# A change to a kernel

A Trainium2 kernel in raw Bass. Each change is traced through the code before it is run; then its result is given, and at the end why.

## The inputs

From the reference program:

~~~python
kernel_name = 'mk_audio_tower_d1_tok_audfeat512_r4_936d05'
~~~

The reference program's inputs, by name, type and shape:

~~~text
x: float32 [64, 32, 250]
L0_tok_W_ve: float32 [128, 32]
L0_tok_b_ve: float32 [128]
L0_tok_W_lin: float32 [128, 128]
L0_tok_b_lin: float32 [128]
L0_attn_w_qkv: float32 [384, 128]
L0_attn_w_out: float32 [128, 128]
L0_attn_b_out: float32 [128]
L0_ffn_attn_w: float32 [128, 1]
L0_ffn_attn_b: float32 [1]
L0_ffn_gate_w: float32 [128, 8]
L0_ffn_gate_b: float32 [8]
L0_ffn_w1: float32 [8, 128, 512]
L0_ffn_b1: float32 [8, 512]
L0_ffn_w2: float32 [8, 512, 128]
L0_ffn_b2: float32 [8, 128]
~~~

## The kernel

This version passes the check below. Parts that the changes do not touch are left out, as marked.

~~~python
import math
from contextlib import ExitStack
import numpy as np
import concourse.bass as bass
from concourse import mybir
F32 = mybir.dt.float32
BF16 = mybir.dt.bfloat16
U32 = mybir.dt.uint32
ALU = mybir.AluOpType
ACT = mybir.ActivationFunctionType
AX_X = mybir.AxisListType.X
B, C, T = 64, 32, 250
D = 128
NH, HD = 8, 16
E, HID, TOPK = 8, 512, 2
P = 125
NT = T // P
U = 4
L = 8
HC = HID // D
VW = HD + 1
RING = 4
H_RING = 4
PIECE = 2 * D
ALPHA = 0.1
LAMBDA = -math.log(0.9)
Q_SCALE = 1.0 / (math.sqrt(HD) * LAMBDA)
EPS = 1e-5
ROWS_DOT, ROWS_MAX = 3 * HD, 96
ROW_K, ROW_1, ROW_M = ROWS_MAX, ROWS_MAX + 1, ROWS_MAX + 2
ROWS_ALL = ROWS_MAX + 4
HG = 4
CG = D // HG
ROWS_X = 3 * C
ROWS_IN = ROWS_X + 4
def bf16_pairs(a):
    return np.ascontiguousarray((np.ascontiguousarray(a).view(np.uint32) >> 16).astype(np.uint16)).view(np.float32)
def constants():
    k = np.arange(P)[:, None]
    q = np.arange(P)[None, :]
    ident = np.eye(D, dtype=np.float32)
    diag = np.zeros((D, NT, P), np.float32)
    diag[:P, 0] = np.maximum(k - q, 0)
    diag[:P, 1] = np.maximum(q - k, 0)
    qrows = np.zeros((D, T), np.float32)
    krows = np.zeros((D, T), np.float32)
    krows[ROW_K, :P] = -np.arange(P)
    qrows[ROW_K] = 1
    krows[ROW_1, :P] = 1
    qrows[ROW_1] = np.arange(T)
    krows[ROW_M:ROW_M + 2] = -1
    m = np.arange(D)
    same = np.equal.outer(m % U, m % U) / np.float32(D)
    own = np.equal.outer(m % U, np.arange(U)).astype(np.float32)
    parts = np.zeros((D, 4), np.float32)
    parts[:2 * C, 0] = parts[[ROWS_X, ROWS_X + 3], 0] = 1
    parts[2 * C:ROWS_X, 1] = parts[ROWS_X + 1, 1] = parts[ROWS_X + 2, 2] = 1
    parts[ROWS_X:ROWS_X + 3, 3] = 1
    tables = (ident, same.astype(np.float32), own, parts)
    rows = np.stack([np.tile(qrows, (1, NH)), np.tile(krows, (1, NH))], axis=1)[ROWS_DOT:ROWS_ALL]
    return (np.ascontiguousarray(np.concatenate(tables, axis=1)),
            bf16_pairs(np.concatenate([ident, diag.reshape(D, -1)], axis=1)),
            bf16_pairs(rows.reshape(ROWS_ALL - ROWS_DOT, -1)), bf16_pairs(np.repeat(parts[ROWS_X:ROWS_IN, 3:], 2 * U * T, axis=1)))
class Row:
    def __init__(self, first, u):
        self.first, self.u = first, u
    def plus(self, k):
        carry, u = divmod(self.u + k, L)
        return Row(self.first + L * carry if carry else self.first, u)
    @property
    def slot(self):
        return self.u % RING
    @property
    def group(self):
        return self.first // U + self.u // U
    @property
    def static(self):
        return isinstance(self.first, int)
    def count(self, each=1, upto=None):
        upto = each if upto is None else upto
        return self.first * each + (self.u * each + upto)
    @property
    def index(self):
        return self.first + self.u if self.u or self.static else self.first
    @property
    def exists(self):
        return not self.static or 0 <= self.first + self.u < B
    def after(self, k):
        return not self.static or self.first + self.u - k >= 0
def run_pipeline(iteration):
    for i in range(-3, B + 2):
        iteration(Row(0, 0).plus(i))
def dma_count(row, each):
    return row.first * (16 * each // RING) + 16 * each * (row.u // RING + 1)
def begins_group(row):
    return row.exists and row.u % U == 0
def attention_phase(nc, h_rows, ws, fills, biases, xt_all, sg_all, identf, attn_b_col, gate_b_row, consts, consts16,
                    stack_rows, ones_rows, x, W_ve,
                    W_lin_T, b_ve, b_lin, w_qkv_T, w_out_T, b_out, attn_w, attn_b, gate_w, gate_b, w1, b1, w2, b2):
    with ExitStack() as ctx:
        def sb(name, shape, dt=F32):
            return ctx.enter_context(nc.sbuf_tensor(name, shape, dt))
        def sem(name):
            return ctx.enter_context(nc.semaphore(name))
        def bank(name):
            return ctx.enter_context(nc.psum_tensor(name, [D, 512], F32))
# ... lines 107 to 110 left out
        ps_qk = bank("ps_qk")
        ps_o = bank("ps_o")
        ps_tail = bank("ps_tail")
        bf_consts = sb("bf_consts", [D, D + NT * P], BF16)
        identb = bf_consts[:, 0:D]
        diag = bf_consts[:, D:].rearrange("p (a t) -> p a t", a=NT)
        stacks = sb("stacks", [D, RING, 2, NH, T], BF16)
        x_raw = sb("x_raw", [D, T])
        x_diff = sb("x_diff", [D, T])
        x_left = sb("x_left", [D, T])
        xs = sb("xs", [D, 2, T])
        keep = sb("keep", [D, 1])
        starts = sb("starts", [D, 2])
        spread_x, spread_g, spread_0 = sb("spread_x", [D, D]), sb("spread_g", [D, 1]), sb("spread_0", [D, 1])
        own = sb("own", [D, U])
        y_q = sb("y_q", [D, T])
        ve1, rs1 = sb("ve1", [D, NT * U]), sb("rs1", [D, NT * U])
        rs_wide = sb("rs_wide", [D, NT, D])
        xh = sb("xh", [D, 2, T])
        xq = sb("xq", [D, 2, 2, T], BF16)
        xe = sb("xe", [D, 2, T], BF16)
        xq_rows = sb("xq_rows", [D, 2, U, T], BF16)
        xe_rows = sb("xe_rows", [D, 2, U, T], BF16)
        w_in = sb("w_in", [D, 4, D], BF16)
        w_out = sb("w_out", [D, D])
        wrf = sb("wrf", [D, 1 + E])
        wrh = sb("wrh", [D, 1 + E], BF16)
        wrl = sb("wrl", [D, 1 + E], BF16)
        power = sb("power", [D, NT * U])
        zero = sb("zero", [D, 1])
        wf = sb("wf", [D, 2 * HID])
        h_all = sb("h_all", [D, L, NT * D])
        st2 = sb("st2", [D, NT, 6])
        mv2 = sb("mv2", [D, NT, 2])
        ve2 = sb("ve2", [D, 2, NT])
        rs2 = sb("rs2", [D, 2, NT])
        xn2 = sb("xn2", [D, NT, D])
        parts = sb("parts", [D, 4, T], BF16)
        v_sb = sb("v_sb", [D, RING, NT, NH, VW])
        mx = sb("mx", [D, NH * NT])
        mxp = sb("mxp", [D, 2, NH * NT], BF16)
        mxt = sb("mxt", [2 * NH * NT, P], BF16)
        pt = sb("pt", [D, NH, NT, T])
        o_sb = sb("o_sb", [D, 2, T])
        o_rec = sb("o_rec", [D, NT, NH])
        o_n = sb("o_n", [D, NT, NH, HD])
        ot = sb("ot", [D, T])
        spare = xt_all[:, B - 8:B, :, :].rearrange("p b a t -> p (b a t)").bitcast(F32)
        const = spare[:, 0:D + U + 4]
        same = const[:, 0:D]
        part_rows = [const[:, D + U + i:D + U + i + 1] for i in range(3)]
        later = [spare[:, D + U + 4:], pt[:].rearrange("p h a t -> p (h a t)")]
        def take(which, shape, dt=F32):
            n = math.prod(shape)
            words = n if dt is F32 else n // 2
            here, later[which] = later[which][:, 0:words], later[which][:, words:]
            here = here if dt is F32 else here.bitcast(dt)
            return here.rearrange("p (a d) -> p a d", a=shape[0]) if len(shape) == 2 else here
        w_linT, b_ve_wide, b_lin_row, b_out_row = (take(0, [D]) for _ in range(4))
        w_qkv = take(0, [3 * D])
        w_ve_wide = take(1, [D])
        b_ve_col, warm = sb("b_ve_col", [D, 1]), sb("warm", [D, 1])
        emb = take(1, [2, D])
        emb_sum = sb("emb_sum", [D, 2])
        emb_c, emb_t, emb_x = take(1, [2, D]), take(1, [2, D]), take(1, [D])
        w_raw, w_rest = take(1, [4, D]), take(1, [4, D])
        w_part = [take(1, [4, D], BF16) for _ in range(3)]
        w_two = [take(1, [4, D], BF16) for _ in range(2)]
        s_const, s_ident, s_x = sem("consts_loaded"), sem("identity_loaded"), sem("x_loaded")
        s_w, s_b = sem("embedding_weights_loaded"), sem("embedding_biases_loaded")
        s_rows, s_bf = [sem(f"stack_rows_loaded{i}") for i in range(RING)], sem("bf16_consts_loaded")
        s_ones, s_wq = sem("ones_loaded"), sem("qkv_weights_loaded")
        s_router, s_bias = sem("router_biases_loaded"), sem("expert_biases_loaded")
        s_wf, s_ws = sem("expert_weights_loaded"), sem("expert_weights_split")
        s_spill = [sem(f"h_row_in_dram{i}") for i in range(L)]
        s_stack = [sem(f"stack_in_place{i}") for i in range(RING)]
        s_mrow = [sem(f"max_rows_in_place{i}") for i in range(RING)]
        s_prep, s_pv, s_pw = sem("prepared_vector"), sem("prepared_pool"), sem("weight_products")
        s_wd, s_wr = sem("weights_by_vector"), sem("router_weights")
        s_wv, s_wo = sem("weights_ready"), sem("other_weights_loaded")
        s_diff, s_scan, s_smooth = sem("x_diff_made"), sem("x_scans"), sem("x_smoothed")
        s_ends = sem("x_ends")
        (s_gx, s_y, s_var, s_ve1, s_rp1, s_rw, s_rb, s_xh, s_xqh, s_xql, s_xe) = (sem(n) for n in (
            "spread_product", "spread_terms", "variance", "variance_out", "rstd1", "rstd1_wide", "rstd1_turned", "x_normed",
            "x_normed_hi", "x_normed_lo", "x_parts"))
        s_xqr = [sem(f"x_normed_rows{i}") for i in range(2)]
        s_xer = [sem(f"x_parts_rows{i}") for i in range(2)]
        (s_qk, s_qkh, s_qkl, s_v, s_vsb) = (sem(n) for n in ("qk_product", "qk_hi", "qk_lo", "v_product", "v_out"))
        (s_s, s_max, s_mh, s_ml, s_mt, s_mr, s_st, s_exp, s_pvp) = (sem(n) for n in (
            "scores", "score_max", "max_hi", "max_lo", "max_turned", "max_rows", "scores_t",
            "exp_done", "pv_product"))
        (s_oev, s_oq, s_rec, s_on, s_ot, s_otb, s_prj, s_h2, s_st2, s_ag2, s_ve2, s_rp2, s_rs2, s_xn2,
         s_x2t, s_x2h, s_x2l, s_sg, s_sgo) = (sem(n) for n in (
            "o_out", "o_by_token", "recip", "o_normed", "o_turned", "o_turned_out", "o_projected",
            "h2_made", "stats2", "aggr2", "var2", "power2", "rstd2", "norm2", "norm2_turned",
            "norm2_hi", "norm2_lo", "router_product", "router_out"))
        def head(which, row, h, rows, lo, n):
            return stacks[0:rows, row.slot, which, h, lo:lo + n]
        def x_group(group):
            return x.rearrange("(g q) c t -> g c q t", q=U)[group]
        def wide(a, n=NT):
            return a.rearrange("p (o d) -> p o d", o=1).broadcast_to([a.shape[0], n, a.shape[1]])
        block = ctx.enter_context(nc.Block())
        @block.sync
        def _(sp):
            sp.dma_start(w_ve_wide[:].rearrange("p (q c) -> p q c", q=U),
                         W_ve.rearrange("d (o c) -> d o c", o=1).broadcast_to([D, U, C])).then_inc(s_w, 16)
            sp.dma_start(w_linT[:], W_lin_T).then_inc(s_w, 16)
            sp.dma_start(x_raw[:], x_group(0)).then_inc(s_x, 16)
            sp.dma_start(b_ve_col[:], b_ve.rearrange("(d o) -> d o", o=1)).then_inc(s_b, 16)
            sp.dma_start(b_lin_row[:], b_lin.partition_broadcast(D)).then_inc(s_b, 16)
            sp.dma_start(identf[:], consts[:, 0:D]).then_inc(s_ident, 16)
            sp.dma_start(const, consts[:, D:]).then_inc(s_const, 16)
            sp.dma_start(own[:], consts[:, 2 * D:2 * D + U]).then_inc(s_const, 16)
            sp.dma_start(w_qkv[:], w_qkv_T).then_inc(s_wq, 16)
            sp.dma_start(b_out_row[:], b_out.partition_broadcast(D)).then_inc(s_wq, 16)
            def max_rows(row):
                sp.wait_ge(s_mr, row.count())
                sp.dma_start(stacks[ROW_M:ROW_M + 2, row.slot, 0, :, :].rearrange("r h (t p) -> r (h t) p", t=NT),
                             mxt[:]).then_inc(s_mrow[row.slot], 16)
            def fill(r):
                sp.dma_start(stacks[ROWS_DOT:ROWS_ALL, r, :, :, :].rearrange("p w h t -> p (w h t)").bitcast(F32),
                             stack_rows).then_inc(s_rows[r], 16)
            def stack(row):
                sp.wait_ge(s_qkh, row.count())
                for which, to, part in ((0, 1, 1), (0, 2, 1), (1, 0, 2), (1, 1, 2)):
                    sp.dma_start(stacks[to * HD:(to + 1) * HD, row.slot, which, :, :],
                                 parts[:, part, :]).then_inc(s_stack[row.slot], 16)
                sp.wait_ge(s_qkl, row.count())
                for which, to, part in ((0, 0, 0), (1, 2, 3)):
                    sp.dma_start(stacks[to * HD:(to + 1) * HD, row.slot, which, :, :],
                                 parts[:, part, :]).then_inc(s_stack[row.slot], 16)
            def next_x(group):
                sp.wait_ge(s_diff, group)
                sp.dma_start(x_raw[:], x_group(group)).then_inc(s_x, 16)
            def normed_rows(group):
                sp.wait_ge(s_xqh, group + 1)
                if group >= 2:
                    sp.wait_ge(s_v, U * (group - 1))
                to = xq_rows[:, group % 2, :, :]
                for n in (0, 2):
                    sp.dma_start(to[n * C:(n + 1) * C], xq[:, 0, 0, :]).then_inc(s_xqr[group % 2], 16)
                sp.dma_start(to[ROWS_X:ROWS_X + 3], xq[0:3 * U, 0, 1, :]).then_inc(s_xqr[group % 2], 16)
                sp.wait_ge(s_xql, group + 1)
                sp.dma_start(to[C:2 * C], xq[:, 1, 0, :]).then_inc(s_xqr[group % 2], 16)
                sp.dma_start(to[ROWS_X + 3:ROWS_IN], xq[0:U, 1, 1, :]).then_inc(s_xqr[group % 2], 16)
            def parts_of_x_rows(group):
                sp.wait_ge(s_xe, 2 * (group + 1))
                if group >= 2:
                    sp.wait_ge(s_prj, U * (group - 1))
                to = xe_rows[:, group % 2, :, :]
                for n, part in enumerate((0, 1, 0)):
                    sp.dma_start(to[n * C:(n + 1) * C], xe[:, part, :]).then_inc(s_xer[group % 2], 16)
            def spill(row):
                sp.wait_ge(s_h2, row.count())
                sp.dma_start(h_rows[row.index], h_all[0:P, row.u, :]).then_inc(s_spill[row.u], 16)
            def load_expert(e):
                if not isinstance(e, int) or e > 0:
                    sp.wait_ge(s_ws, 8 * e)
                sp.dma_start(wf[:, 0:HID], w1[e]).then_inc(s_wf, 16)
                sp.dma_start(wf[:, HID:].rearrange("p (c o) -> p c o", c=HC),
                             w2[e].rearrange("(c p) o -> p c o", p=D)).then_inc(s_wf, 16)
# ... lines 273 to 309 left out
        def _(pool):
# ... lines 311 to 313 left out
            def differences(group):
                pool.wait_ge(s_x, group * 16 + 16)
                if group > 0:
                    pool.wait_ge(s_smooth, group * 2)
                pool.tensor_tensor(x_diff[:, 1:T], x_raw[:, 1:T], x_raw[:, 0:T - 1], ALU.subtract).then_inc(s_diff, 1)
            def both_averages(group):
                pool.wait_ge(s_scan, group * 2 + 2)
                pool.wait_ge(s_ends, group * 3 + 3)
                if group > 0:
                    pool.wait_ge(s_xh, group)
                    pool.wait_ge(s_xe, 2 * group)
                pool.tensor_tensor(xs[:, 0, :], x_left[:], x_diff[:], ALU.add).then_inc(s_smooth, 1)
                pool.wait_ge(s_smooth, group * 2 + 1)
                pool.memset(x_diff[:, 0:1], 0.0).then_inc(s_smooth, 1)
            def deviation_of_inputs(group):
                pool.wait_ge(s_ve1, group + 1)
                if group > 0:
                    pool.wait_ge(s_rw, group)
                pool.tensor_tensor(rs1[0:P, :], ve1[0:P, :], power[0:P, :], ALU.pow).then_inc(s_rp1, 1)
            def normed_low(group):
                pool.wait_ge(s_xqh, group + 1)
                pool.tensor_tensor(xq[:, 1, :, :], xh[:], xq[:, 0, :, :], ALU.subtract).then_inc(s_xql, 1)
            def parts_of_x(group):
                pool.wait_ge(s_smooth, group * 2 + 1)
                if group > 0:
                    pool.wait_ge(s_xer[(group - 1) % 2], 48 * ((group - 1) // 2 + 1))
                pool.tensor_tensor(xe[:, 0, :], xs[:, 0, :], zero[:].broadcast_to([D, T]), ALU.add).then_inc(s_xe, 1)
                pool.wait_ge(s_xe, group * 2 + 1)
                pool.tensor_tensor(xe[:, 1, :], xs[:, 0, :], xe[:, 0, :], ALU.subtract).then_inc(s_xe, 1)
            def deviation(row):
                pool.wait_ge(s_ve2, row.count(2))
                pool.tensor_tensor(rs2[0:P, 0, :], ve2[0:P, 0, :], power[0:P, 0:NT], ALU.pow).then_inc(s_rp2, 1)
                pool.wait_ge(s_rp2, row.count())
                pool.tensor_tensor(rs2[0:P, 1, :], ve2[0:P, 1, :], rs2[0:P, 0, :], ALU.mult).then_inc(s_rs2, 1)
            def split_piece(e, j):
                pool.wait_ge(s_wf, e * 32 + 32)
                of = slice(j * PIECE, (j + 1) * PIECE)
                pool.tensor_tensor(ws[:, e, 0, of], wf[:, of], zero[:].broadcast_to([D, PIECE]), ALU.add).then_inc(s_ws, 1)
                pool.wait_ge(s_ws, e * 8 + (2 * j + 1))
                pool.tensor_tensor(ws[:, e, 1, of], wf[:, of], ws[:, e, 0, of], ALU.subtract).then_inc(s_ws, 1)
            pool.memset(v_sb[:], 1.0).then_inc(s_pv, 1)
            pool.memset(fills[0], 1.0).then_inc(s_pv, 1)
            pool.wait_ge(s_prep, 3)
            pool.wait_ge(s_pv, 5)
            differences(0)
# ... lines 359 to 382 left out
        def _(act):
            act.wait_ge(s_prep, 1)
            act.activation(warm[:], keep[:], ACT.Exp)
            def rstd_wide(group):
                act.wait_ge(s_rp1, group + 1)
                if group > 0:
                    act.wait_ge(s_rb, group)
                of = rs1[0:P, :].rearrange("p (t o u) -> p t o u", t=NT, o=1).broadcast_to([P, NT, C, U])
                act.copy(rs_wide[0:P, :, :].rearrange("p t (c u) -> p t c u", u=U), of).then_inc(s_rw, 1)
            def normed_high(group):
                act.wait_ge(s_xh, group + 1)
                if group > 0:
                    act.wait_ge(s_xqr[(group - 1) % 2], 80 * ((group - 1) // 2 + 1))
                act.copy(xq[:, 0, :, :], xh[:]).then_inc(s_xqh, 1)
            act.wait_ge(s_pw, 3)
            act.copy(emb_x[:].rearrange("p (c u) -> p c u", u=U),
                     ps_in[:, 2 * D:3 * D].rearrange("p (u c) -> p c u", u=U)).then_inc(s_wv, 1)
            act.copy(emb_t[:].rearrange("p a d -> p (a d)"), ps_in[:, 2 * D:4 * D]).then_inc(s_wv, 1)
            act.wait_ge(s_pw, 5)
            act.mul(w_raw[0:ROWS_X, 0, :], ps_tail[0:ROWS_X, 0:D], Q_SCALE).then_inc(s_wv, 1)
            act.copy(w_raw[0:ROWS_X, 1:3, :].rearrange("p a d -> p (a d)"), ps_tail[0:ROWS_X, D:3 * D]).then_inc(s_wv, 1)
            act.wait_ge(s_pw, 6)
            act.mul(w_raw[ROWS_X:D, 0, :], ps_o[ROWS_X:D, 0:D], Q_SCALE).then_inc(s_wv, 1)
            act.copy(w_raw[ROWS_X:D, 1:3, :].rearrange("p a d -> p (a d)"), ps_o[ROWS_X:D, D:3 * D]).then_inc(s_wv, 1)
            rstd_wide(0)
            normed_high(0)
            act.wait_ge(s_pv, 4)
            def normed(row):
                act.wait_ge(s_rs2, row.count())
                if row.after(1):
                    act.wait_ge(s_x2t, row.plus(-1).count())
                for t in range(NT):
                    act.activation(xn2[0:P, t, :], h_all[0:P, row.u, t * D:(t + 1) * D], ACT.Identity,
                                   bias=rs2[0:P, 1, t:t + 1], scale=rs2[0:P, 0, t:t + 1]).then_inc(s_xn2, 1)
            def h2_out(row):
                act.wait_ge(s_prj, row.count())
                if row.after(L):
                    act.wait_ge(s_spill[row.u], 16 * (row.first // L))
                act.copy(h_all[0:P, row.u, :], ps_tail[0:P, 0:NT * D]).then_inc(s_h2, 1)
            def qk_hi(row):
                act.wait_ge(s_qk, row.count())
                if row.after(1):
                    act.wait_ge(s_stack[row.plus(-1).slot], dma_count(row.plus(-1), 6))
                act.copy(parts[:, 1:3, :], ps_qk[:, 0:2 * T].rearrange("p (a t) -> p a t", a=2)).then_inc(s_qkh, 1)
            def v_out(row):
                act.wait_ge(s_v, row.count())
                act.copy(v_sb[0:P, row.slot, :, :, 0:HD],
                         ps_tail[0:P, 0:NT * D].rearrange("p (t h d) -> p t h d", t=NT, h=NH)).then_inc(s_vsb, 1)
            def exps(row, h):
                act.wait_ge(s_st, row.count(NH, h + 1))
                if h % HG == 0 and row.after(1):
                    act.wait_ge(s_pvp, row.plus(-1).count(2, h // HG + 1))
                act.activation(pt[0:P, h, :, :].rearrange("p a t -> p (a t)"),
                               ps_st[h % 2][0:P, 0:NT * T], ACT.Exp, scale=LAMBDA).then_inc(s_exp, 1)
            def max_out(row):
                act.wait_ge(s_mt, row.count())
                if row.after(1):
                    act.wait_ge(s_mrow[row.plus(-1).slot], dma_count(row.plus(-1), 1))
                act.copy(mxt[:], ps_max[0:2 * NH * NT, :]).then_inc(s_mr, 1)
            def o_out(row, g):
                act.wait_ge(s_pvp, row.count(2, g + 1))
                if row.after(1):
                    act.wait_ge(s_oq, row.plus(-1).count())
                act.copy(o_sb[:, g, :], ps_o[:, 0:T]).then_inc(s_oev, 1)
            def o_turned_out(row):
                act.wait_ge(s_ot, row.count())
                if row.after(1):
                    act.wait_ge(s_prj, row.plus(-1).count())
                act.copy(ot[:], ps_tail[:, 0:T]).then_inc(s_otb, 1)
            def norm2_hi(row):
                act.wait_ge(s_x2t, row.count())
                act.copy(xt_all[:, row.index, 0, :], ps_qk[:, 0:T]).then_inc(s_x2h, 1)
            def iteration(i):
                ahead, new, nxt, old, done = (i.plus(k) for k in (6, 3, 1, -1, -2))
                for h in range(NH):
                    if i.exists:
                        exps(i, h)
                    if h == 0 and new.exists:
                        qk_hi(new)
                    if h == 2 and old.exists:
                        o_out(old, 1)
                    if h == 2 and new.exists:
                        v_out(new)
                    if h == 3 and nxt.exists:
                        max_out(nxt)
                    if h == 3 and done.exists:
                        normed(done)
                    if h == 4 and done.exists:
                        norm2_hi(done)
                    if h == 4 and begins_group(ahead) and ahead.group > 0:
                        rstd_wide(ahead.group)
                    if h == 5 and old.exists:
                        o_turned_out(old)
                    if h == 5 and i.exists:
                        o_out(i, 0)
                    if h == 7 and begins_group(ahead) and ahead.group > 0:
                        normed_high(ahead.group)
                    if h == 7 and old.exists:
                        h2_out(old)
            run_pipeline(iteration)
        @block.vector
        def _(dve):
            dve.memset(keep[:], 1.0 - ALPHA).then_inc(s_prep, 1)
            dve.memset(x_diff[:, 0:1], 0.0).then_inc(s_prep, 1)
            dve.memset(ps_o[:, 0:T], 0.0).then_inc(s_prep, 1)
            kept = keep[:].broadcast_to([D, T - 1])
            def ends(group):
                dve.wait_ge(s_diff, group + 1)
                if group > 0:
                    dve.wait_ge(s_smooth, group * 2)
                dve.tensor_scalar(starts[:], x_diff[:, 0:T:T - 1], 1.0 / ALPHA, None, ALU.mult).then_inc(s_ends, 1)
            def average_forward(group):
                dve.wait_ge(s_ends, group * 3 + 1)
                dve.tensor_tensor_scan(x_left[:, 1:T], kept, x_diff[:, 1:T], starts[:, 0:1],
                                       ALU.mult, ALU.add).then_inc(s_scan, 1)
                dve.tensor_copy(x_left[:, 0:1], starts[:, 0:1]).then_inc(s_ends, 1)
            def average_backward(group):
                dve.wait_ge(s_scan, group * 2 + 1)
                dve.tensor_tensor_scan(x_diff[:, T - 2::-1], kept, x_diff[:, T - 2::-1], starts[:, 1:2],
                                       ALU.mult, ALU.add).then_inc(s_scan, 1)
                dve.tensor_copy(x_diff[:, T - 1:T], starts[:, 1:2]).then_inc(s_ends, 1)
            def spread_terms(group):
                dve.wait_ge(s_gx, group + 1)
                if group > 0:
                    dve.wait_ge(s_var, group)
                dve.scalar_tensor_tensor(y_q[:], ps_in[:, 0:T], spread_g[:, 0:1], xs[:, 0, :], ALU.add,
                                         ALU.mult).then_inc(s_y, 1)
            def variance_out(group):
                dve.wait_ge(s_var, group + 1)
                if group > 0:
                    dve.wait_ge(s_rp1, group)
                dve.tensor_scalar(ve1[0:P, :], ps_in[0:P, 2 * D:2 * D + NT * U], spread_0[0:P, 0:1], None,
                                  ALU.add).then_inc(s_ve1, 1)
            def normed_inputs(group):
                dve.wait_ge(s_rb, group + 1)
                if group > 0:
                    dve.wait_ge(s_xql, group)
                dve.tensor_tensor(xh[:], xs[:], wide(ps_in[:, 0:T]), ALU.mult).then_inc(s_xh, 1)
            dve.memset(b_ve_wide[:], 0.0).then_inc(s_prep, 1)
            dve.wait_ge(s_prep, 4)
            dve.wait_ge(s_b, 16 * 2)
            dve.tensor_scalar(b_ve_wide[:], b_ve_wide[:], b_ve_col[:, 0:1], None, ALU.add).then_inc(s_wv, 1)
# ... lines 525 to 567 left out
            def score_max(row, h):
                dve.wait_ge(s_s, row.count(NH, h + 1))
                if h == 0 and row.after(1):
                    dve.wait_ge(s_ml, row.plus(-1).count())
                dve.tensor_reduce(mx[0:P, h * NT:(h + 1) * NT],
                                  ps_s[h % 2][0:P, 0:NT * T].rearrange("p (a t) -> p a t", a=NT),
                                  AX_X, ALU.max).then_inc(s_max, 1)
            def max_parts(row):
                dve.wait_ge(s_max, row.count(NH))
                if row.after(1):
                    dve.wait_ge(s_mt, row.plus(-1).count())
                dve.tensor_copy(mxp[0:P, 0, :], mx[0:P, :]).then_inc(s_mh, 1)
                dve.wait_ge(s_mh, row.count())
                dve.tensor_tensor(mxp[0:P, 1, :], mx[0:P, :], mxp[0:P, 0, :], ALU.subtract).then_inc(s_ml, 1)
            def stats(row, src, st, s_stat):
                for t in range(NT):
                    dve.bn_stats(st[0:P, t, :], src(t)).then_inc(s_stat, 1)
            def aggregate(row, st, mv, ve, s_agg, s_var):
                for t in range(NT):
                    dve.bn_aggr(mv[0:P, t, :], st[0:P, t, :]).then_inc(s_agg, 1)
                dve.wait_ge(s_agg, row.count(NT))
                dve.tensor_scalar(ve[0:P, 0, :], mv[0:P, :, 1], EPS, None, ALU.add).then_inc(s_var, 1)
                dve.tensor_scalar(ve[0:P, 1, :], mv[0:P, :, 0], -1.0, None, ALU.mult).then_inc(s_var, 1)
            def low(row, dst, psum, hi, s_hi, s_lo):
                dve.wait_ge(s_hi, row.count())
                dve.tensor_tensor(dst, psum, hi, ALU.subtract).then_inc(s_lo, 1)
            def o_normed(row):
                dve.wait_ge(s_oq, row.count())
                o = ps_tail[0:P, :].rearrange("p (t h d) -> p t h d", t=NT, h=NH)
                dve.reciprocal(o_rec[0:P, :, :], o[:, :, :, HD]).then_inc(s_rec, 1)
                dve.wait_ge(s_rec, row.count())
                rec = o_rec[0:P, :, :].rearrange("p t (h o) -> p t h o", o=1).broadcast_to([P, NT, NH, HD])
                dve.tensor_tensor(o_n[0:P, :, :, :], o[:, :, :, 0:HD], rec, ALU.mult).then_inc(s_on, 1)
            def router_out(row):
                dve.wait_ge(s_sg, row.count())
                dve.tensor_copy(sg_all[0:P, row.index, :, :].rearrange("p t e -> p (t e)"),
                                ps_o[0:P, 0:NT * (1 + E)]).then_inc(s_sgo, 1)
            def iteration(i):
                scan, ahead, new, mid, nxt, old, done = (i.plus(k) for k in (7, 6, 3, 2, 1, -1, -2))
                scans = begins_group(scan) and scan.group > 0
                begins = begins_group(ahead) and ahead.group > 0
                for h in range(NH):
                    row, g = (nxt, NH - 1) if h == 0 else (mid, h - 1)
                    if row.exists:
                        score_max(row, g)
# ... lines 613 to 629 left out
                    if h == 3 and scans:
                        average_forward(scan.group)
                    if h == 4 and old.exists:
                        o_normed(old)
                    if h == 4 and scans:
                        average_backward(scan.group)
# ... lines 636 to 644 left out
        def _(pe):
# ... lines 646 to 660 left out
            def spread_product(group):
                pe.wait_ge(s_smooth, group * 2 + 1)
                if group > 0:
                    pe.wait_ge(s_xh, group)
                pe.matmul(ps_in[:, 0:T], spread_x[:], xs[:, 0, :], start=True, stop=True).then_inc(s_gx, 1)
            def variance(group):
                pe.wait_ge(s_y, group + 1)
                for t in range(NT):
                    last = pe.matmul(ps_in[0:P, 2 * D + t * U:2 * D + (t + 1) * U], y_q[:, t * P:(t + 1) * P], own[:],
                                     start=True, stop=True)
                last.then_inc(s_var, 1)
            def turn_rstd(group, max_out):
                pe.wait_ge(s_rw, group + 1)
                if max_out is not None:
                    pe.wait_ge(s_mr, max_out.count())
                turn(ps_in, lambda t: rs_wide[0:P, t, :]).then_inc(s_rb, 1)
            def turn(dst, src):
                for t in range(NT):
                    last = pe.transpose(dst[:, t * P:(t + 1) * P], src(t), identf[0:P, 0:P])
                return last
            def qk(row):
                if row.u % U == 0:
                    pe.wait_ge(s_xqr[row.group % 2], 80 * (row.group // 2 + 1))
                if row.after(6):
                    pe.wait_ge(s_x2l, row.plus(-6).count())
                elif row.after(1):
                    pe.wait_ge(s_qkl, row.plus(-1).count())
                for a in range(2):
                    last = pe.matmul(ps_qk[:, a * T:(a + 1) * T], w_in[0:ROWS_IN, a, :],
                                     xq_rows[0:ROWS_IN, row.group % 2, row.u % U, :], start=True, stop=True)
                last.then_inc(s_qk, 1)
            def values(row):
                if row.after(5):
                    pe.wait_ge(s_h2, row.plus(-5).count())
                elif row.after(1):
                    pe.wait_ge(s_vsb, row.plus(-1).count())
                for t in range(NT):
                    last = pe.matmul(ps_tail[0:P, t * D:(t + 1) * D],
                                     xq_rows[0:ROWS_IN, row.group % 2, row.u % U, t * P:(t + 1) * P],
                                     w_in[0:ROWS_IN, 2, :], start=True, stop=True)
                last.then_inc(s_v, 1)
            pe.wait_ge(s_wd, 6)
            pe.wait_ge(s_const, 32)
            spread_product(0)
            pe.wait_ge(s_prep, 4)
            pe.matmul(ps_o[:, 0:3 * D], emb_t[:, 1, :], w_qkv[:], start=True, stop=True).then_inc(s_pw, 1)
            variance(0)
            turn_rstd(0, None)
            pe.wait_ge(s_wd, 15)
            def scores(row, h):
                if h == 0:
                    if not row.after(RING):
                        pe.wait_ge(s_rows[row.slot], 16)
                    pe.wait_ge(s_stack[row.slot], dma_count(row, 6))
                if h >= 2 or row.after(1):
                    pe.wait_ge(s_max, row.count(NH, h - 1))
                for t in range(NT):
                    last = pe.matmul(ps_s[h % 2][0:P, t * T:(t + 1) * T], head(0, row, h, ROWS_MAX, t * P, P),
                                     head(1, row, h, ROWS_MAX, 0, T), start=True, stop=True)
                last.then_inc(s_s, 1)
            def turn_max(row):
                pe.wait_ge(s_ml, row.count())
                if row.after(1):
                    pe.wait_ge(s_mr, row.plus(-1).count())
                else:
                    pe.wait_ge(s_bf, 16)
                ahead, past = row.plus(5), row.plus(4)
                if begins_group(ahead):
                    pe.wait_ge(s_ve1, ahead.group + 1)
                elif begins_group(past):
                    pe.wait_ge(s_xh, past.group + 1)
                pe.transpose(ps_max[0:2 * NH * NT, :], mxp[0:P, :, :].rearrange("p a h -> p (a h)"),
                             identb[0:P, 0:P]).then_inc(s_mt, 1)
            def scores_t(row, h):
                if h == 0:
                    pe.wait_ge(s_mrow[row.slot], dma_count(row, 1))
                if h >= 2 or row.after(1):
                    pe.wait_ge(s_exp, row.count(NH, h - 1))
                for t in range(NT):
                    dst = ps_st[h % 2][0:P, t * T:(t + 1) * T]
                    pe.matmul(dst, head(1, row, h, ROWS_ALL, t * P, P), head(0, row, h, ROWS_ALL, 0, T),
                              start=True, stop=True)
                    last = pe.matmul(dst[:, t * P:(t + 1) * P], identb[0:P, 0:P], diag[0:P, t, :],
                                     start=False, stop=True, skip_group_check=True)
                last.then_inc(s_st, 1)
            def weigh(row, g):
                pe.wait_ge(s_exp, row.count(NH, HG * (g + 1)))
                if g == 0:
                    pe.wait_ge(s_vsb, row.count())
                    if row.after(1):
                        pe.wait_ge(s_oev, row.plus(-1).count(2))
                elif row.after(2):
                    pe.wait_ge(s_sgo, row.plus(-2).count())
                else:
                    pe.wait_ge(s_oev, row.count(2, 1))
                for k in range(NT):
                    for j in range(HG):
                        last = pe.matmul(ps_o[CG * j:CG * j + VW, 0:T],
                                         v_sb[0:P, row.slot, k, HG * g + j, :], pt[0:P, HG * g + j, k, :],
                                         start=(k == 0), stop=(k == NT - 1))
                last.then_inc(s_pvp, 1)
            def turn_to_tokens(row):
                if row.plus(4).exists:
                    pe.wait_ge(s_vsb, row.plus(4).count())
                else:
                    pe.wait_ge(s_h2, row.plus(-1).count())
                pe.wait_ge(s_oev, row.count(2))
                for t in range(NT):
                    for g in range(2):
                        last = pe.transpose(ps_tail[0:P, (2 * t + g) * D:(2 * t + g + 1) * D],
                                            o_sb[:, g, t * P:(t + 1) * P], identf[:])
                last.then_inc(s_oq, 1)
            def turn_o(row):
                pe.wait_ge(s_on, row.count())
                turn(ps_tail, lambda t: o_n[0:P, t, :, :].rearrange("p h d -> p (h d)")).then_inc(s_ot, 1)
            def project(row):
                pe.wait_ge(s_otb, row.count())
                if row.u % U == 0:
                    pe.wait_ge(s_xer[row.group % 2], 48 * (row.group // 2 + 1))
                if not row.after(1):
                    pe.wait_ge(s_ones, 16)
                    pe.wait_ge(s_wo, 16 * 3)
                for t in range(NT):
                    dst = ps_tail[0:P, t * D:(t + 1) * D]
                    pe.matmul(dst, ot[:, t * P:(t + 1) * P], w_out[:], start=True, stop=False)
                    last = pe.matmul(dst, xe_rows[0:ROWS_IN, row.group % 2, row.u % U, t * P:(t + 1) * P],
                                     w_in[0:ROWS_IN, 3, :], start=False, stop=True)
                last.then_inc(s_prj, 1)
            def turn_norm2(row):
                if row.plus(5).exists:
                    pe.wait_ge(s_qkl, row.plus(5).count())
                pe.wait_ge(s_xn2, row.count(NT))
                turn(ps_qk, lambda t: xn2[0:P, t, :]).then_inc(s_x2t, 1)
            def router(row):
                if row.plus(2).exists:
                    pe.wait_ge(s_oev, row.plus(2).count(2, 1))
                else:
                    pe.wait_ge(s_sgo, row.plus(-1).count())
                pe.wait_ge(s_x2l, row.count())
                if not row.after(1):
                    pe.wait_ge(s_wr, 2)
                for t in range(NT):
                    dst = ps_o[0:P, t * (1 + E):(t + 1) * (1 + E)]
                    for n, (part, w) in enumerate(((0, wrh), (0, wrl), (1, wrh))):
                        last = pe.matmul(dst, xt_all[:, row.index, part, t * P:(t + 1) * P], w[:],
                                         start=(n == 0), stop=(n == 2))
                last.then_inc(s_sg, 1)
            def iteration(i):
                ahead, new, mid, nxt, old, done = (i.plus(k) for k in (6, 3, 2, 1, -1, -2))
                begins = begins_group(ahead) and ahead.group > 0
                for h in range(NH):
                    if i.exists:
                        scores_t(i, h)
                    row, g = (nxt, NH - 1) if h == 0 else (mid, h - 1)
                    if row.exists:
                        scores(row, g)
                    if h == 0 and new.exists:
                        qk(new)
                    if h == 0 and begins:
                        spread_product(ahead.group)
                    if h == 1 and old.exists:
                        weigh(old, 1)
                    if h == 1 and begins:
                        variance(ahead.group)
                    if h == 2 and new.exists:
                        values(new)
                    if h == 2 and nxt.exists:
                        turn_max(nxt)
                    if h == 4 and old.exists:
                        turn_to_tokens(old)
                    if h == 4 and i.exists:
                        weigh(i, 0)
                    if h == 4 and done.exists:
                        turn_norm2(done)
                    if h == 5 and old.exists:
                        turn_o(old)
                    if h == 5 and begins:
                        turn_rstd(ahead.group, nxt if nxt.exists else None)
                    if h == 7 and old.exists:
                        project(old)
                    if h == 7 and done.exists:
                        router(done)
            run_pipeline(iteration)
def experts_phase(nc, h_rows, ws, fills, biases, xt_all, sg_all, identf, attn_b_col, gate_b_row, out):
    with ExitStack() as ctx:
        def sb(name, shape, dt=F32):
            return ctx.enter_context(nc.sbuf_tensor(name, shape, dt))
        def sem(name):
            return ctx.enter_context(nc.semaphore(name))
        def bank(name):
            return ctx.enter_context(nc.psum_tensor(name, [D, 512], F32))
        ps_h = [bank(f"ps_h{i}") for i in range(4)]
        ps_e = [bank(f"ps_e{i}") for i in range(2)]
        ps_y = bank("ps_y")
        ps_r = bank("ps_r")
        ones, iota = fills
        b1f, b2f = biases
        h_ring = sb("h_ring", [D, H_RING, NT * D])
        small = sb("small", [B, 16])
        tok_wt = sb("tok_wt", [D, NT, B])
        logit_raw = sb("logit_raw", [B, E])
        logit = sb("logit", [B, E])
        gate_e = sb("gate_e", [B, E])
        gate = sb("gate", [B, E])
        top = sb("top", [B, 8])
# ... lines 866 to 894 left out
        def _(sp):
            def load_row(b):
                sp.dma_start(h_ring[0:P, b % H_RING, :], h_rows[b]).then_inc(s_hrow[b % H_RING], 16)
            for b in range(H_RING):
                load_row(b)
            sp.wait_ge(s_rv, 15)
            sp.dma_start(chosen[:], top_i[:, 0:TOPK]).then_inc(s_idx, 16)
            for b in range(B):
                sp.wait_ge(s_o, b + 1)
                sp.dma_start(out[b].rearrange("(t p) d -> p t d", p=P),
                             out_sb[0:P, :].rearrange("p (t d) -> p t d", t=NT)).then_inc(s_w_out, 16)
                if b + H_RING < B:
                    load_row(b + H_RING)
            sp.wait_ge(s_w_out, 16 * B)
        @block.gpsimd
        def _(pool):
            pool.memset(small[:, 8:9], 0.0).then_inc(s_zero, 1)
        @block.scalar
        def _(act):
            act.wait_ge(s_rv, 2)
            act.activation(tok_e, tok, ACT.Exp, bias=small[:, 0:1], accum_out=small[:, 1:2]).then_inc(s_ra, 1)
            act.wait_ge(s_rv, 8)
            act.activation(gate_e[:], logit[:], ACT.Exp, bias=small[:, 3:4], accum_out=small[:, 4:5]).then_inc(s_ra, 1)
            act.wait_ge(s_zero, 1)
            act.activation(small[:, 10:11], small[:, 8:9], ACT.Gelu)
            def hidden(b, k, s):
                if b > 0:
                    act.wait_ge(s_hl, s - 1)
                for half in range(2):
                    act.wait_ge(s_h, s * 2 + half + 1)
                    for j in range(2):
                        c = 2 * half + j
                        last = act.activation(hid[:, k, c, :], ps_h[2 * k + half][:, j * T:(j + 1) * T], ACT.Gelu,
                                              bias=b1_sel[:, c, k, b:b + 1])
                    last.then_inc(s_hid, 1)
            def output(b, k, s):
                act.wait_ge(s_e, s + 1)
                if b > 0:
                    act.wait_ge(s_y, s - 1)
                act.activation(eo[:, k, :], ps_e[k][:, 0:T], ACT.Gelu, bias=b2_sel[:, k, b:b + 1]).then_inc(s_eo, 1)
            act.wait_ge(s_rv, 18)
            run_rows(hidden, output)
        @block.vector
        def _(dve):
# ... lines 939 to 987 left out
            def hidden(b, k, s):
                dve.wait_ge(s_hid, s * 2 + 2)
                if b > 0:
                    dve.wait_ge(s_e, s - 1)
                dve.tensor_copy(hid_h[:, k, :, :], hid[:, k, :, :]).then_inc(s_hh, 1)
                dve.wait_ge(s_hh, s + 1)
                dve.tensor_tensor(hid_l[:, k, :, :], hid[:, k, :, :], hid_h[:, k, :, :], ALU.subtract).then_inc(s_hl, 1)
            def output(b, k, s):
                dve.wait_ge(s_eo, s + 1)
                if k == 0:
                    if b > 0:
                        dve.wait_ge(s_y, s)
                    dve.tensor_scalar(y0[:], eo[:, 0, :], weight_bc[:, 0, b:b + 1], None, ALU.mult).then_inc(s_y, 1)
                    return
                dve.wait_ge(s_y, s)
                if b > 0:
# ... lines 1004 to 1006 left out
            def finish(b):
                dve.wait_ge(s_yt, b + 1)
                dve.wait_ge(s_hrow[b % H_RING], 16 * (b // H_RING + 1))
                if b > 0:
                    dve.wait_ge(s_w_out, 16 * b)
                dve.tensor_tensor(out_sb[0:P, :], ps_y[0:P, 0:NT * D], h_ring[0:P, b % H_RING, :], ALU.add).then_inc(s_o, 1)
            run_rows(hidden, output, finish)
        @block.tensor
        def _(pe):
# ... lines 1016 to 1041 left out
            def load_choices(b):
                return nc.values_load_multi_w_load_instructions(
                    chosen[0:1, b * TOPK:(b + 2) * TOPK], engines=[mybir.EngineType.PE], min_val=0, max_val=E - 1,
                    skip_runtime_bounds_check_because="they are max_index's places among E columns")[1]
# ... lines 1046 to 1056 left out
            def output(b, k, s, e):
                pe.wait_ge(s_hl, s + 1)
                if b > 0:
                    pe.wait_ge(s_eo, s - 1)
                for c in range(HC):
                    for n, (wp, part) in enumerate(((0, hid_h), (0, hid_l), (1, hid_h))):
                        last = pe.matmul(ps_e[k][:, 0:T], ws[:, e, wp, HID + c * D:HID + (c + 1) * D], part[:, k, c, :],
                                         start=(c == 0 and n == 0), stop=(c == HC - 1 and n == 2))
                last.then_inc(s_e, 1)
            def finish(b):
                pe.wait_ge(s_y, b * 2 + 2)
                if b > 0:
                    pe.wait_ge(s_o, b)
                for t in range(NT):
                    last = pe.transpose(ps_y[0:P, t * D:(t + 1) * D], y[:, t * P:(t + 1) * P], identf[:])
                last.then_inc(s_yt, 1)
            e = [*load_choices(0), *load_choices(2)]
            def choices_ahead(b):
                if b % 2 == 0 and b + 4 < B:
                    e.extend(load_choices(b + 4))
# ... lines 1077 to 1091 left out
def bass_audio_tower(nc, consts, consts16, stack_rows, ones_rows, x, W_ve, W_lin_T, b_ve, b_lin, w_qkv_T, w_out_T, b_out,
                     attn_w, attn_b, gate_w, gate_b, w1, b1, w2, b2, out):
    with ExitStack() as ctx:
        def sb(name, shape, dt=F32):
            return ctx.enter_context(nc.sbuf_tensor(name, shape, dt))
        h_rows = nc.dram_tensor("h_rows", (B, P, NT * D), F32, kind="Internal").ap()
# ... lines 1098 to 1109 left out
def kernel(x, L0_tok_W_ve, L0_tok_b_ve, L0_tok_W_lin, L0_tok_b_lin, L0_attn_w_qkv, L0_attn_w_out,
# ... lines 1111 to 1114 left out
    qkv = np.asarray(L0_attn_w_qkv)
    qk = qkv[:2 * D].reshape(2, NH, HD, D).transpose(0, 2, 1, 3).reshape(2 * D, D)
    qkv_T = np.concatenate([qk, qkv[2 * D:]]).T
    consts, consts16, stack_rows, ones_rows = constants()
# ... lines 1119 to 1127 left out
    for name, a in laid_out.items():
        a = np.ascontiguousarray(a)
        arrays[f"in_{name}"] = a
        args.append(nc.dram_tensor(f"in_{name}", a.shape, mybir.dt.from_np(a.dtype), kind="ExternalInput").ap())
    args.append(nc.dram_tensor("out_h", (B, T, D), F32, kind="ExternalOutput").ap())
    bass_audio_tower(nc, *args)
    got = run_bass_kernel_spmd(nc, [arrays], core_ids=[0])
    return got.results[0]["out_h"]
~~~

## The check

Each version is built for the chip and then run in the instruction-level simulator with its race detector on. The run must end, and the outputs must be finite and agree with the reference within bounds. A version can fail by a data race, a semaphore race, a deadlock, NaN or inf, wrong values, a read of memory that it has not written, or a refusal by the build. The simulator fills memory that was never written with NaN and refuses most reads of bytes that still belong to an earlier tile.

## Change 1, to the kernel above

~~~diff
--- before.py
+++ after.py
@@ -22,6 +22,7 @@
 RING = 4
 H_RING = 4
 PIECE = 2 * D
+PT_RING = NH + NH // 2
 ALPHA = 0.1
 LAMBDA = -math.log(0.9)
 Q_SCALE = 1.0 / (math.sqrt(HD) * LAMBDA)
@@ -150,7 +151,7 @@
         mx = sb("mx", [D, NH * NT])
         mxp = sb("mxp", [D, 2, NH * NT], BF16)
         mxt = sb("mxt", [2 * NH * NT, P], BF16)
-        pt = sb("pt", [D, NH, NT, T])
+        pt = sb("pt", [D, PT_RING, NT, T])
         o_sb = sb("o_sb", [D, 2, T])
         o_rec = sb("o_rec", [D, NT, NH])
         o_n = sb("o_n", [D, NT, NH, HD])
@@ -206,6 +207,8 @@
             "norm2_hi", "norm2_lo", "router_product", "router_out"))
         def head(which, row, h, rows, lo, n):
             return stacks[0:rows, row.slot, which, h, lo:lo + n]
+        def weights_of(row, h):
+            return pt[0:P, (row.count(NH, h)) % PT_RING, :, :]
         def x_group(group):
             return x.rearrange("(g q) c t -> g c q t", q=U)[group]
         def wide(a, n=NT):
@@ -430,20 +433,20 @@
                          ps_tail[0:P, 0:NT * D].rearrange("p (t h d) -> p t h d", t=NT, h=NH)).then_inc(s_vsb, 1)
             def exps(row, h):
                 act.wait_ge(s_st, row.count(NH, h + 1))
-                if h % HG == 0 and row.after(1):
-                    act.wait_ge(s_pvp, row.plus(-1).count(2, h // HG + 1))
-                act.activation(pt[0:P, h, :, :].rearrange("p a t -> p (a t)"),
+                if h == HG and row.after(1):
+                    act.wait_ge(s_pvp, row.plus(-1).count())
+                act.activation(weights_of(row, h).rearrange("p a t -> p (a t)"),
                                ps_st[h % 2][0:P, 0:NT * T], ACT.Exp, scale=LAMBDA).then_inc(s_exp, 1)
             def max_out(row):
                 act.wait_ge(s_mt, row.count())
                 if row.after(1):
                     act.wait_ge(s_mrow[row.plus(-1).slot], dma_count(row.plus(-1), 1))
                 act.copy(mxt[:], ps_max[0:2 * NH * NT, :]).then_inc(s_mr, 1)
-            def o_out(row, g):
-                act.wait_ge(s_pvp, row.count(2, g + 1))
+            def o_out(row):
+                act.wait_ge(s_pvp, row.count())
                 if row.after(1):
                     act.wait_ge(s_oq, row.plus(-1).count())
-                act.copy(o_sb[:, g, :], ps_o[:, 0:T]).then_inc(s_oev, 1)
+                act.copy(o_sb[:].rearrange("p g t -> p (g t)"), ps_o[:, 0:2 * T]).then_inc(s_oev, 1)
             def o_turned_out(row):
                 act.wait_ge(s_ot, row.count())
                 if row.after(1):
@@ -460,7 +463,7 @@
                     if h == 0 and new.exists:
                         qk_hi(new)
                     if h == 2 and old.exists:
-                        o_out(old, 1)
+                        o_out(old)
                     if h == 2 and new.exists:
                         v_out(new)
                     if h == 3 and nxt.exists:
@@ -473,8 +476,6 @@
                         rstd_wide(ahead.group)
                     if h == 5 and old.exists:
                         o_turned_out(old)
-                    if h == 5 and i.exists:
-                        o_out(i, 0)
                     if h == 7 and begins_group(ahead) and ahead.group > 0:
                         normed_high(ahead.group)
                     if h == 7 and old.exists:
@@ -743,28 +744,26 @@
                     last = pe.matmul(dst[:, t * P:(t + 1) * P], identb[0:P, 0:P], diag[0:P, t, :],
                                      start=False, stop=True, skip_group_check=True)
                 last.then_inc(s_st, 1)
-            def weigh(row, g):
-                pe.wait_ge(s_exp, row.count(NH, HG * (g + 1)))
-                if g == 0:
-                    pe.wait_ge(s_vsb, row.count())
-                    if row.after(1):
-                        pe.wait_ge(s_oev, row.plus(-1).count(2))
-                elif row.after(2):
+            def weigh(row):
+                pe.wait_ge(s_exp, row.count(NH))
+                pe.wait_ge(s_vsb, row.count())
+                if row.after(2):
                     pe.wait_ge(s_sgo, row.plus(-2).count())
-                else:
-                    pe.wait_ge(s_oev, row.count(2, 1))
-                for k in range(NT):
-                    for j in range(HG):
-                        last = pe.matmul(ps_o[CG * j:CG * j + VW, 0:T],
-                                         v_sb[0:P, row.slot, k, HG * g + j, :], pt[0:P, HG * g + j, k, :],
-                                         start=(k == 0), stop=(k == NT - 1))
+                elif row.after(1):
+                    pe.wait_ge(s_oev, row.plus(-1).count())
+                for g in range(2):
+                    for k in range(NT):
+                        for j in range(HG):
+                            last = pe.matmul(ps_o[CG * j:CG * j + VW, g * T:(g + 1) * T],
+                                             v_sb[0:P, row.slot, k, HG * g + j, :], weights_of(row, HG * g + j)[:, k, :],
+                                             start=(k == 0), stop=(k == NT - 1))
                 last.then_inc(s_pvp, 1)
             def turn_to_tokens(row):
                 if row.plus(4).exists:
                     pe.wait_ge(s_vsb, row.plus(4).count())
                 else:
                     pe.wait_ge(s_h2, row.plus(-1).count())
-                pe.wait_ge(s_oev, row.count(2))
+                pe.wait_ge(s_oev, row.count())
                 for t in range(NT):
                     for g in range(2):
                         last = pe.transpose(ps_tail[0:P, (2 * t + g) * D:(2 * t + g + 1) * D],
@@ -792,8 +791,8 @@
                 pe.wait_ge(s_xn2, row.count(NT))
                 turn(ps_qk, lambda t: xn2[0:P, t, :]).then_inc(s_x2t, 1)
             def router(row):
-                if row.plus(2).exists:
-                    pe.wait_ge(s_oev, row.plus(2).count(2, 1))
+                if row.plus(1).exists:
+                    pe.wait_ge(s_oev, row.plus(1).count())
                 else:
                     pe.wait_ge(s_sgo, row.plus(-1).count())
                 pe.wait_ge(s_x2l, row.count())
@@ -819,7 +818,7 @@
                     if h == 0 and begins:
                         spread_product(ahead.group)
                     if h == 1 and old.exists:
-                        weigh(old, 1)
+                        weigh(old)
                     if h == 1 and begins:
                         variance(ahead.group)
                     if h == 2 and new.exists:
@@ -828,8 +827,6 @@
                         turn_max(nxt)
                     if h == 4 and old.exists:
                         turn_to_tokens(old)
-                    if h == 4 and i.exists:
-                        weigh(i, 0)
                     if h == 4 and done.exists:
                         turn_norm2(done)
                     if h == 5 and old.exists:
~~~

### Trace

1. Hunks in diff order.
 - `PT_RING = NH + NH // 2` is a new constant, 12.
 - `pt` grows from 8 to 12 slots of [NT, T] fp32.
 - `weights_of(row, h)` maps a row and head to `pt` slot `row.count(NH, h) % 12`.
 - `exps` takes its slot from `weights_of`; its `s_pvp` wait moves to `h == HG` only and counts one per row.
 - `o_out` loses `g` and copies `ps_o[:, 0:2 * T]` to all of `o_sb`; `s_oev` now rises once per row.
 - ACT iteration: one `o_out(old)` at h = 2; `o_out(i, 0)` at h = 5 is removed.
 - `weigh` does both head groups, in columns g*T to (g+1)*T of `ps_o`; `s_pvp` rises once per row; the waits are merged.
 - `turn_to_tokens` and `router` have new `s_oev` counts.
 - PE iteration: one `weigh(old)` at h = 1; `weigh(i, 0)` at h = 4 is removed.

2. Slot arithmetic. `run_pipeline` uses a Python range, so `first` is always an int and the modulo is a constant. Row 0 uses slots 0 to 7. Row 1 starts at 8 and uses 8 to 11, then 0 to 3. Row 2 starts at 16 % 12 = 4 and uses 4 to 11. Row 3 starts at 0 again. Row 63 starts at 504 % 12 = 0. The slice at `[0:P, slot, :, :]` is [125, 2, 250]; flattened it matches the 500 columns of `ps_st`.

3. Is a `pt` slot overwritten before PE has read it? Element 8r+h reuses the slot of element 8r+h-12. For h = 4..7 that is row r-1, heads 0..3. The line `act.wait_ge(s_pvp, row.plus(-1).count())` at h = 4 waits for r, so `weigh(r-1)` has ended. For h = 0..3 it is row r-2, heads 4..7. ACT waited for `s_pvp >= r-1` while at row r-1, h = 4, earlier on its own queue. Row 1, heads 0..3 meets fresh slots 8 to 11. The ring is safe.

4. Setup tiles also live in `pt` through `later[1]`. The takes add up to 128 + 256 + 256 + 256 + 128 + 512 + 512 + 768 + 512 = 3328 words, below the old 4000. Row 0 still writes slots 0 to 7 first, as it did, and slots 8 to 11 hold no setup tile.

5. Space: `pt` goes from 16000 to 24000 bytes per partition. Large printed tensors: `xt_all` 64000 and `ws` 32768 by their indexing, `stacks` 32000, `pt` 24000, `h_all` 8192, the two row buffers 8000, `v_sb` 4352, `sg_all` about 4608, `wf` 4096; the rest of the printed ones sum to roughly 23000. That is about 205000 bytes against about 208 KiB, 212992. The `fills` and `biases` shapes are left out, so an exact total cannot be formed; nothing printed shows an overflow.

6. Is the order on `ps_o` kept? `weigh(r)` runs in iteration r+1, h = 1. For r = 5 it waits for `s_sgo >= 4`, so `router_out(3)` has ended. `router(3)` ran in iteration 5, h = 7, after waiting for `row.plus(1).count()` = 5, that is `o_out(4)`. So `weigh(5)` follows the read of row 4. `weigh(1)` waits for `s_oev >= 1`, `o_out(0)`. `weigh(0)` waits for `s_exp >= 8`, and ACT's setup reads of `ps_o` come earlier on ACT's queue. At the end, `router(62)` in iteration 64 waits for `s_oev >= 64`, given by `o_out(63)` at h = 2 of that iteration; `router(63)` takes the `s_sgo` branch, after that. No collision appears.

7. Can the queues block each other? In iteration i PE reaches `weigh(i-1)` at h = 1, needing `s_exp >= 8i`, all of the previous iteration's exps. ACT reaches `o_out(i-1)` at h = 2 after `exps(i, 2)`, which needs `scores_t(i, 2)`; PE issues that after `weigh` and needs only exps(i, 0). `exps(i, 4)` needs `weigh(i-1)`, issued long before. `turn_to_tokens(i-1)` at h = 4 needs `s_oev >= i`, already in ACT's path. `o_out` needs `s_oq` of the row before, from iteration i-1. No cycle is visible; the `router_out` position is left out, but `weigh`'s wait for it stands at the same place as before.

8. Accumulation in one bank: g = 1 begins with `start=True` in the same bank and quadrants as g = 0. The Trainium skill's PSUM page says such a flag clears bits over the bank in the quadrants written, not data. By then g = 0 has had both its k passes, so nothing more is to be added to it. Each j is its own quadrant (32j). 500 fp32 columns fit the 512 of a bank. This is legal.

9. Who writes every byte that `o_out` now reads? It reads 128 partitions by columns 0 to 499. `weigh` writes only `ps_o[CG * j:CG * j + VW, ...]`, partitions 32j to 32j+16. Partitions 32j+17 to 32j+31 must come from elsewhere. The printed `dve.memset(ps_o[:, 0:T], 0.0)` covers columns 0 to 249. The setup product `pe.matmul(ps_o[:, 0:3 * D], emb_t[:, 1, :], ...)` covers all 128 partitions for columns 0 to 383. The router writes columns 0 to 17 only.

10. What about columns 384 to 499 on those 60 partitions? A 17-row matmul does not write data to the rest of its quadrant; the skill states that the data of inactive partitions is untouched. The old `o_out` read only 0:T, which the memset covered; the new one reaches past it, and no hunk widens the memset. Parts of the setup on DVE and PE are left out, but no printed line writes `ps_o` beyond column 383 on these partitions.

11. Following it: `o_out(0)`, in iteration 1, reads e.g. `ps_o[17, 384]`, which was never written and is NaN in the simulator. If the read is let through, the NaN lands in `o_sb[17, 1, 134]`, and `turn_to_tokens` passes the whole 128 rows through PE with `identf`. The consumer reads `d` 0 to 16 of each 32, but the bad read comes before that.

12. Weighing: ring slots, waits and counts hold by steps 3, 6 and 7. The one fault is the read of step 9, certain on every schedule at row 0's `o_out`. It is first a read of never-written PSUM; NaN on the way is its other face. The forecast is failure by an unwritten read.

Verdict before the run: it reads memory that it has not written, or goes out of bounds (chance of passing: 7 in 100).

### Result

The version read memory that it had not written, or went out of bounds.

~~~text
RuntimeError: Attempt to read data for psum tensor ps_o (id: 7) accessed memory that's partially uninitialized
~~~

## Trying a fix

Steps 9 to 11 found this fault: "ps_o (id: 7)" is partially uninitialized at the read of `ps_o[:, 0:2 * T]`, in columns 384 to 499 of the gap partitions. The setup memset must cover the new width, `0:2 * T`, before that read.

~~~diff
--- before.py
+++ after.py
@@ -486,5 +486,5 @@
             dve.memset(keep[:], 1.0 - ALPHA).then_inc(s_prep, 1)
             dve.memset(x_diff[:, 0:1], 0.0).then_inc(s_prep, 1)
-            dve.memset(ps_o[:, 0:T], 0.0).then_inc(s_prep, 1)
+            dve.memset(ps_o[:, 0:2 * T], 0.0).then_inc(s_prep, 1)
             kept = keep[:].broadcast_to([D, T - 1])
             def ends(group):
~~~

All 500 columns are now written on 128 partitions. PE waits for `s_prep` 4 before its printed setup product, and ACT follows through `s_pw`, so the wider memset precedes `o_out(0)`. No count or allocation changes, and the failing version had already been built. The remaining risk is a hidden ordering fault among the left-out setup and `router_out` lines; the printed ring and semaphore waits recount cleanly. Chance of passing: 92 in 100.

The patched version passed the check.

The run confirms that the one widened memset closes the reported read, and that no second fault stood behind it in the check; the patched version was not run on a chip. It cures the fault: the added 250 columns get defined zeros. No wait, count or allocation changes, and nothing of the change is given up. The forecast's remark on left-out setup and `router_out` lines stays a reservation, since a pass does not show those lines.

## Why change 1 failed

The check decides the case: a copy out of PSUM may not read memory that was never written, even where the values are later ignored. Before the change `o_out` read only `ps_o[:, 0:T]`, and `dve.memset(ps_o[:, 0:T], 0.0)` covered exactly that on all 128 partitions.

On a chip (not run) the columns would hold what an earlier kernel left, or 0.0 in the first kernel of a fresh process. `o_normed` uses only d 0 to 16 of each 32, but the rows pass through `pe.transpose`, so harm is unclear.

The trace in hindsight. The cause was reached before the run. Steps 9 and 10 decided it, and they hold: they set the copy's 500 columns against 250 from the memset and 383 as the last column of the setup product. Step 5 left `fills` and `biases` unsized; the run reached simulation, so space is settled. Step 10 rested on no left-out setup line writing past column 383; the message names no columns, but it shows that such lines did not write all that the copy reads. The patched version keeps the ring and the waits of steps 3, 6 and 7, so the check accepted those; that settles nothing about the chip.

To carry over. When a copy out of PSUM is widened while matmuls fill only some partitions of each quadrant, list what wrote the remaining partitions over every newly read column, the one-time memset and the setup products included.
